# A change to a kernel

A Trainium2 kernel in raw Bass. Each change is traced through the code before it is run; then its result is given, and at the end why.

## The inputs

From the reference program:

~~~python
kernel_name = 'mk_flamingo_gated_d4_seqx_r8_242e2e'
~~~

The reference program's inputs, by name, type and shape:

~~~text
x: float32 [16, 64, 128]
ctx_1024: float32 [16, 64, 128]
fside_Bx16_0: float32 [16, 16]
mask_Bx1xSxS2_ff0: float32 [16, 1, 64, 64]
g_xattn: float32 [4]
g_ffn: float32 [4]
L0_xattn_Wq: float32 [128, 128]
L0_xattn_bq: float32 [128]
L0_xattn_Wk: float32 [128, 128]
L0_xattn_bk: float32 [128]
L0_xattn_Wv: float32 [128, 128]
L0_xattn_bv: float32 [128]
L0_ffn_W1: float32 [512, 128]
L0_ffn_b1: float32 [512]
L0_ffn_W2: float32 [128, 512]
L0_ffn_b2: float32 [128]
L0_ffn_scale: float32 []
L1_xattn_ln1_w: float32 [128]
L1_xattn_ln1_b: float32 [128]
L1_xattn_ln2_w: float32 [128]
L1_xattn_ln2_b: float32 [128]
L1_xattn_Wq: float32 [128, 1024]
L1_xattn_Wkv: float32 [128, 2048]
L1_xattn_Wout: float32 [1024, 128]
L1_ffn_clip_x: float32 [1]
L1_ffn_clip_down: float32 [1]
L1_ffn_w_gate: float32 [352, 128]
L1_ffn_w_up: float32 [352, 128]
L1_ffn_w_down: float32 [128, 352]
L2_xattn_wo_w: float32 [128, 128]
L2_xattn_wo_b: float32 [128]
L2_ffn_router_w: float32 [8, 128]
L2_ffn_gate_w: float32 [8, 352, 128]
L2_ffn_up_w: float32 [8, 352, 128]
L2_ffn_down_w: float32 [8, 128, 352]
L3_xattn_W_Q: float32 [128, 128]
L3_xattn_b_Q: float32 [128]
L3_xattn_W_K: float32 [128, 128]
L3_xattn_b_K: float32 [128]
L3_xattn_W_V: float32 [128, 128]
L3_xattn_b_V: float32 [128]
L3_xattn_W_O: float32 [128, 128]
L3_xattn_b_O: float32 [128]
L3_ffn_w1: float32 [8, 128, 512]
L3_ffn_b1: float32 [8, 512]
L3_ffn_w2: float32 [8, 512, 128]
L3_ffn_b2: float32 [8, 128]
L3_ffn_wr: float32 [128, 8]
L3_ffn_br: float32 [8]
~~~

## The kernel

This version passes the check below. Parts that the changes do not touch are left out, as marked.

~~~python
from contextlib import ExitStack
import concourse.bass as bass
# ... lines 3 to 8 stand in the diff
RMAX = bass.bass_isa.ReduceOp.max
P = 128
B, S = 16, 64
NT = B * S // P
NTOK = B * S
NG, GT = 2, 512
TPG = GT // P
HP, NH = 8, 16
DK = P // NH
D1 = 64
INNER = NH * D1
EPS = 1e-5
QMAX = 127.0
# ... lines 22 to 29 stand in the diff
    shape = list(a.shape)
    shape[axis] = n
    return a.to_broadcast(shape)
def wait_past(eng, sem, n):
    if not isinstance(n, int) or n > 0:
        eng.wait_ge(sem, n)
def within(i):
    return not isinstance(i, int) or 0 <= i < NT
class Chain:
    def __init__(self, eng, sem, base=0):
        self.eng, self.sem, self.n, self.base = eng, sem, 0, base
    def __call__(self, ins):
        self.n += 1
# ... lines 43 to 49 stand in the diff
    with ExitStack() as ctx:
        def sb(name, shape, dt=F32):
            return ctx.enter_context(nc.sbuf_tensor(name, shape, dt))
        def ps(name, shape, dt=F32):
            return ctx.enter_context(nc.psum_tensor(name, shape, dt))
        def sem(name):
            return ctx.enter_context(nc.semaphore(name))
        X = sb("X", [P, NT, P])
        C = sb("C", [P, NT, P])
        ctxT = sb("ctxT", [P, NTOK])
        packed = sb("packed", [P, sum(n for _, n in PACK)])
        place, at = {}, 0
# ... lines 62 to 68 stand in the diff
        TG = sb("TG", [P, 8])
        stats = sb("stats", [P, NT, 6])
# ... lines 71 to 78 left out
        XN = sb("XN", [P, NT, P])
        XNT = sb("XNT", [P, NTOK])
        CT = sb("CT", [P, NTOK])
        wkv0 = sb("wkv0", [P, 2 * P])
        bkv0 = sb("bkv0", [P, 2 * P])
# ... lines 84 to 93 stand in the diff
        wo2 = sb("wo2", [P, P])
        bo2 = sb("bo2", [1, P])
# ... lines 96 to 104 left out
        b2_3 = sb("b2_3", [NE, P])
        QT = sb("QT", [P, HP * P])
        KALL = sb("KALL", [P, HP * P])
        KM = sb("KM", [P, 2, 2048])
# ... lines 109 to 121 left out
        SQ = KM[:, 0, :].rearrange("p (t n) -> p t n", t=NT)
        nt = sb("nt", [P, NT * 32])
        ss = sb("ss", [P, NT * 32])
# ... lines 125 to 131 stand in the diff
        GM = KM[:, 0, :].rearrange("p (c n) -> p c n", n=NTOK)
        FM = sb("FM", [P, FF // 2, P])
# ... lines 134 to 150 left out
        SIL = sb("SIL", [P, 2, GT])
        TMP = sb("TMP", [P, NTOK])
        lg = sb("lg", [P, NT, NE])
        l1st = sb("l1st", [P, NT])
        eq = sb("eq", [P, NT, NE])
# ... lines 156 to 165 stand in the diff
        pD = ps("pD", [P, GT])
        pE = ps("pE", [P, GT])
        pT = pE[:].bitcast(BF16)
        ld_x, ld_c, ld_c0, ld_ctx, ld_l0, ld_l0f, ld_l1, ld_l1f, ld_l2, ld_l3 = [
            sem("ld_" + n) for n in ("x", "context", "consts", "ctx", "l0", "l0f", "l1", "l1f", "l2", "l3")]
        cst = sem("cst")
        zeroed = sem("zeroed")
        tg_ready = sem("tg_ready")
        ln_bn, ln_ch, ln_var, ln_rstd, ln_xn, ln_tr, ln_T = [
            sem("ln_" + n) for n in ("bn", "ch", "var", "rstd", "xn", "tr", "T")]
        dch, ach = sem("dve_chain"), sem("act_chain")
        pch = sem("pool_chain")
        a0 = {n: sem("a0_" + n) for n in ("kv", "kvc", "sq", "ss", "rn", "kvn", "outer", "kvm", "q", "qc", "o", "x")}
        f0 = {n: sem("f0_" + n) for n in ("fac", "ones", "p", "pm", "e", "em", "h", "gelu", "g", "gm", "b2", "o", "x")}
        a1 = {n: sem("a1_" + n) for n in ("q", "qmul", "qadd", "k", "kc", "v", "vc", "ct", "s", "sub", "exp", "ch",
                                          "norm", "tr", "et", "av", "ot", "o", "x")}
        f1 = {n: sem("f1_" + n) for n in ("wb", "wt", "wtc", "sd", "sb", "so", "amax", "all", "ex", "xq", "xt", "xtc",
# ... lines 183 to 198 stand in the diff
                sp.dma_start(dst, A[name]).then_inc(s, 16)
            load(ctxT[:], "ctxT", ld_ctx)
# ... lines 201 to 213 left out
            sp.wait_ge(zeroed, 1)
# ... lines 215 to 219 left out
            for dst, name in ((wo2, "wo2"), (bo2, "bo2"), (amask, "amask"), (rt2, "rt2")):
                load(dst[:], name, ld_l2)
# ... lines 222 to 257 stand in the diff
                    pool.wait_ge(cst, 2)
                pool.tensor_tensor(rstd[:], var[:], mhalf[:, 0:NT], ALU.pow).then_inc(ln_rstd, 1)
# ... lines 260 to 262 left out
            pool.memset(KM[:, 0, :], 0.0).then_inc(zeroed, 1)
            ln(3)
            ln(4)
            def shift(i):
                for h in range(2):
# ... lines 268 to 272 left out
                    for hp in range(4):
                        sh = SH[:, 4 * h + hp, bass.ds(i * 2, 2)]
                        last = pool.tensor_tensor(qt[:, 2 * hp:2 * hp + 2, :], km[:, 2 * hp:2 * hp + 2, :],
# ... lines 276 to 292 left out
            def prep(a, i, k):
# ... lines 294 to 296 left out
                pool.tensor_tensor(KM[:, k, 0:512].rearrange("p (b r s) -> p b r s", b=2, r=4),
                                   bc(a["kall"][:, bass.ds(i * P, P)].rearrange("p (b s) -> p b s", b=2), 2, 4),
                                   bc(bc(qmask, 2, S), 1, 2), ALU.mult).then_inc(s["qk"], 1)
# ... lines 300 to 303 left out
            for n, a in enumerate(ATT):
# ... lines 305 to 312 left out
                with pool.Fori(1, NT // 2) as j:
# ... lines 314 to 319 stand in the diff
            act.wait_ge(ld_c0, 16)
            act.activation(TG[:], gates, ACT.Tanh).then_inc(tg_ready, 1)
            def turned(k, dst, w=None, b=None):
                t = turn_of(k)
                act.wait_ge(ln_tr, 2 * t + 1)
                if w is None:
                    act.copy(dst[:, 0:GT], pB[:, 0, :]).then_inc(ln_T, 1)
                else:
                    act.activation(dst[:, 0:GT], pB[:, 0, :], ACT.Identity, scale=w, bias=b).then_inc(ln_T, 1)
# ... lines 329 to 356 left out
            def keys(i):
                for h in range(2):
                    act.wait_ge(a1["k"], i * 2 + h + 1)
                    for x in range(2):
                        r = slice(64 * x, 64 * x + 64)
                        last = act.copy(km1[r, 4 * h:4 * h + 4, :, x, :],
                                        pB[r, h, :].rearrange("p (h b s) -> p h b s", h=4, b=2))
                    last.then_inc(a1["kc"], 1)
            def values(i):
                for b in range(2):
                    act.wait_ge(a1["v"], i * 2 + b + 1)
                    for x in range(2):
                        r = slice(64 * x, 64 * x + 64)
                        last = act.copy(vm1[r, b, :, 64 * x:64 * x + 64],
                                        pB[r, b, :].rearrange("p (h d) -> p h d", h=HP))
                    last.then_inc(a1["vc"], 1)
            def exps(i):
                act.wait_ge(a1["sub"], i + 1)
                act.activation(E[:], E[:], ACT.Exp, scale=float(D1) ** -0.5).then_inc(a1["exp"], 1)
            def weights(i):
# ... lines 377 to 383 stand in the diff
                    weights(i - 1)
# ... lines 385 to 395 left out
            act.activation(qs[:, 4:6], clips, ACT.Exp, scale=-1.0).then_inc(f1["ex"], 1)
            act.wait_ge(f1["xt"], 1)
            act.copy(XQT[:], pT).then_inc(f1["xtc"], 1)
# ... lines 399 to 406 left out
            for n, a in enumerate(ATT):
# ... lines 408 to 422 left out
                def etx(i):
                    for h in range(2):
                        act.wait_ge(s["tr"], i * 2 + h + 1)
                        act.copy(ET[:, 4 * h:4 * h + 4, :].rearrange("p h q -> p (h q)"), pC[:, h, :]).then_inc(s["et"], 1)
                def otx(i):
                    act.wait_ge(s["otr"], i + 1)
                    act.copy(OT[:, 0, :], pE[:, 0:P]).then_inc(s["ot"], 1)
# ... lines 430 to 438 left out
                with act.Fori(2, NT) as i:
                    step(i)
# ... lines 441 to 477 stand in the diff
            dve.wait_ge(ld_l0, 48)
            for t in range(NT):
                dve.wait_ge(a0["kv"], t + 1)
                dve.tensor_tensor(KV[:, t, :], (pA, pC)[t % 4 // 2][:, t % 2, 0:2 * P], bkv0[:], ALU.add
                                  ).then_inc(a0["kvc"], 1)
            dve.wait_ge(ld_c0, 16)
            dve.tensor_copy(identb[:], ident)
            dve.wait_ge(tg_ready, 1)
            link(dve.tensor_scalar(gdiag[:], bdiag, TG[:, 0:1], None, ALU.mult))
            def stat(t, src):
                dve.bn_stats(stats[:, t, :], src[:, t, :]).then_inc(ln_bn, 1)
            def ln(k, src, dst, turned=None, w=None, b=None):
# ... lines 490 to 497 left out
                dve.tensor_tensor(var[:], m2[:], dd[:], ALU.add).then_inc(ln_var, 1)
# ... lines 499 to 547 left out
            for j, first in enumerate((1, 2, 9, 10)):
                last = dve.tensor_copy(FAC[:, j, :].rearrange("p (k b) -> p k b", k=4),
# ... lines 550 to 558 left out
            for c in range(FF):
                half = slice(64 * (c % 2), 64 * (c % 2) + 64)
                even = pD[half, P:2 * P].rearrange("p (t c) -> p c t", c=4)
                last = dve.tensor_tensor(FM[half, c // 2, :].rearrange("p (k t) -> p k t", k=4),
# ... lines 563 to 565 left out
            dve.tensor_tensor(X[:], X[:], bc(b2g[:], 1, NT), ALU.add).then_inc(f0["b2"], 1)
# ... lines 567 to 596 left out
            def queries(i):
                for h in range(2):
# ... lines 599 to 601 left out
                    for hp in range(4):
                        sl = slice(2 * hp, 2 * hp + 2)
                        last = dve.tensor_tensor(
# ... lines 605 to 669 left out
            dve.tensor_scalar(gsc[:], wsc[:, 0:6], qs[:, 2:3], None, ALU.mult).then_inc(f1["all"], 1)
            for n in range(NG * 3):
# ... lines 672 to 679 left out
                last = dve.tensor_reduce(hmx[:, n:n + 1], hf, AXX, ALU.max, apply_absolute_value=True)
# ... lines 681 to 698 left out
            for n, a in enumerate(ATT):
# ... lines 700 to 704 left out
                for q in range(4):
                    dve.wait_ge(s["v"], q + 1)
                    src = (pD[:], pC[:, 0, :], pC[:, 1, :], pD[:])[q]
                    for w in range(2):
                        last = dve.tensor_scalar(
# ... lines 710 to 727 left out
                def subtract(i):
# ... lines 729 to 745 left out
                def residualx(i):
                    dve.wait_ge(s["o"], i + 1)
                    xt = X[:, i, :]
# ... lines 749 to 772 left out
                with dve.Fori(2, NT) as i:
# ... lines 774 to 840 stand in the diff
                return pe.matmul(o, l, r, start=start, stop=stop, skip_group_check=True)
            def turn(k, src):
                for t in range(NT):
                    pe.wait_ge(ln_xn, NT * k + t + 1)
# ... lines 845 to 874 left out
            for t in range(NT):
                if t % 4 == 0:
                    pe.wait_ge(a0["qc"], t // 4 + 1)
                for b in range(2):
                    c0 = t * P + b * 64
# ... lines 880 to 894 left out
            def hidden(n):
                g, c = n // FF, n % FF
                wait_past(pe, f0["gelu"], n - 1)
                sl = slice(g * GT, g * GT + GT)
                mm(pA[:, n % 2, :], w1_0[:, c * P:c * P + P], XNT[:, sl], stop=False)
                mm(pA[:, n % 2, :], EM[:, c, :], PM[:, sl], start=False).then_inc(f0["h"], 1)
            hidden(0)
            for n in range(NG * FF):
# ... lines 903 to 905 left out
                if n % 2:
                    pe.wait_ge(f0["gelu"], n + 1)
                    wait_past(pe, f0["gm"], n // 2 - 1)
                    sl = slice(g * GT, g * GT + GT)
# ... lines 910 to 977 left out
            def transpose(i):
                pe.wait_ge(a1["norm"], i + 1)
                wait_past(pe, a1["ot"], i * 2)
                for hp in range(HP):
                    ins = pe.transpose(pC[:, hp // 4, (hp % 4) * P:(hp % 4) * P + P], ev1[:, hp, :], ident)
                    if hp % 4 == 3:
                        ins.then_inc(a1["tr"], 1)
# ... lines 985 to 993 left out
            def output(i):
                pe.wait_ge(a1["ot"], i * 2 + 2)
                wait_past(pe, a1["x"], i)
                for hp in range(HP):
                    ins = mm(pD[:, 0:P], OT[:, hp, :], wo1[:, hp, :], start=(hp == 0), stop=(hp == HP - 1))
                ins.then_inc(a1["o"], 1)
# ... lines 1000 to 1025 left out
            for n in range(NG * 3):
                g, c = n // 3, n % 3
                wait_past(pe, f1["h"], n - 1)
                sl = slice(g * GT, g * GT + GT)
# ... lines 1030 to 1038 left out
            for n, a in enumerate(ATT):
# ... lines 1040 to 1044 left out
                else:
                    pe.wait_ge(ld_l3, 128)
                    for g in range(NG):
                        mm(pA[:, g, :], wqk3[:, 0, :], XNT[:, g * GT:g * GT + GT]).then_inc(s["qkv"], 1)
                        mm(pB[:, g, :], wqk3[:, 1, :], ctxT[:, g * GT:g * GT + GT]).then_inc(s["qkv"], 1)
# ... lines 1050 to 1060 left out
                    ins.then_inc(s["v"], 1)
                ev = E[:].rearrange("p (h x) s -> p h (x s)", x=2)
# ... lines 1063 to 1071 stand in the diff
                def turn_output(i):
                    pe.wait_ge(s["on"], i + 1)
                    wait_past(pe, s["ot"], i)
                    pe.transpose(pE[:, 0:P], O[:].rearrange("p h d -> p (h d)"), ident).then_inc(s["otr"], 1)
                def transpose(i):
                    pe.wait_ge(s["exp"], i + 1)
                    wait_past(pe, s["on"], i)
                    wait_past(pe, s["et"], i * 2)
                    for hp in range(HP):
                        ins = pe.transpose(pC[:, hp // 4, (hp % 4) * P:(hp % 4) * P + P], ev[:, hp, :], ident)
                        if hp % 4 == 3:
                            ins.then_inc(s["tr"], 1)
                def output(i):
                    pe.wait_ge(s["ot"], i + 1)
                    wait_past(pe, s["x"], i * (2 if n == 0 else 1))
                    if n == 0:
                        mm(pD[:, 0:P], ones[0:1, :], a["bo"][:], stop=False)
                    mm(pD[:, 0:P], OT[:, 0, :], a["wo"][:], start=(n == 1)).then_inc(s["o"], 1)
# ... lines 1090 to 1110 left out
                with pe.Fori(1, NT // 2) as j:
                    step(j * 2, 0)
# ... lines 1113 to 1120 stand in the diff
                    o = pC[:, 0, t * NE:t * NE + NE]
# ... lines 1122 to 1176 stand in the diff
    from concourse.bass_utils import run_bass_kernel_spmd as run
    v = {k: np.asarray(a) for k, a in inputs.items()}
# ... lines 1179 to 1184 stand in the diff
    small = {
        "ident": np.eye(P, dtype=np.float32),
# ... lines 1187 to 1191 left out
        "qmask": (part[:, None] % 32 // DK == np.arange(4)[None, :]).astype(np.float32),
        "gates": np.broadcast_to(np.stack([v["g_xattn"], v["g_ffn"]], 1).reshape(1, 8), (P, 8)),
# ... lines 1194 to 1199 stand in the diff
        "x": tiles(v["x"]), "ctx": tiles(v["ctx_1024"]), "ctxT": lay(v["ctx_1024"].reshape(NTOK, P).T),
        "tokmask": (part[:, None] % B == tok[None, :] // S).astype(np.float32),
# ... lines 1202 to 1211 left out
        "wg_a": lay(v["L1_ffn_w_gate"][:256].reshape(2, P, P).transpose(1, 0, 2)), "wg_b": lay(v["L1_ffn_w_gate"][256:]),
        "wu_a": lay(v["L1_ffn_w_up"][:256].reshape(2, P, P).transpose(1, 0, 2)), "wu_b": lay(v["L1_ffn_w_up"][256:]),
# ... lines 1214 to 1227 stand in the diff
    out = nc.dram_tensor("out", (B, S, P), F32, kind="ExternalOutput").ap()
    flamingo(nc, A, out)
    r = run(nc, [{"in_" + k: a for k, a in L.items()}], core_ids=[0])
    return r.results[0]["out"]
~~~

## The check

Each version is built for the chip and then run in the instruction-level simulator with its race detector on. The run must end, and the outputs must be finite and agree with the reference within bounds. A version can fail by a data race, a semaphore race, a deadlock, NaN or inf, wrong values, a read of memory that it has not written, or a refusal by the build. The simulator fills memory that was never written with NaN and refuses most reads of bytes that still belong to an earlier tile.

## Change 1, to the kernel above

~~~diff
--- before.py
+++ after.py
@@ -3,6 +3,8 @@
 from concourse import mybir
 F32 = mybir.dt.float32
 BF16 = mybir.dt.bfloat16
+U32 = mybir.dt.uint32
+I32 = mybir.dt.int32
 ALU = mybir.AluOpType
 ACT = mybir.ActivationFunctionType
 AXX = mybir.AxisListType.X
@@ -22,8 +24,10 @@
 ROUND = 1.5 * 2.0 ** 23
 NE = 8
 I2, I3 = 352, 512
-CH2 = [(0, 128), (128, 128), (256, 96)]
-CH3 = [(c * 128, 128) for c in range(4)]
+NSLOT = NT + NE - 1
+FIRST = 3
+EXP2 = (2 * 3 * P, 3 * P)
+EXP3 = (4 * P + 4, 4 * P)
 FF = 4
 def bc(ap, axis, n):
     a = ap.unsqueeze(axis)
@@ -43,7 +47,7 @@
         ins.then_inc(self.sem, 1)
         self.eng.wait_ge(self.sem, self.n + self.base)
 PACK = [("ident", P), ("bdiag", P), ("hmask", NH), ("par", 2), ("erank", NE), ("gates", 8), ("lnw", 4), ("bq0", 1),
-        ("bqk3", 2), ("clips", 2), ("lscale", 1), ("kmask", 4), ("qmask", 4)]
+        ("bqk3", 2), ("clips", 2), ("lscale", 1), ("kmask", 4), ("qmask", 4), ("before", P), ("tileno", NSLOT)]
 LNS = ["ctx", "l0x", "l0f", "l1a", "l1b", "l1f", "l2x", "l2f", "l3x", "l3f"]
 TURNED = [n for n in LNS if n not in ("l1a", "l1f")]
 def flamingo(nc, A, out):
@@ -62,7 +66,7 @@
         for name, n in PACK:
             place[name] = packed[:, at:at + n]
             at += n
-        ident, bdiag, hmask, par, erank, gates, lnw, bq0, bqk3, clips, lscale, kmask, qmask = [place[n] for n, _ in PACK]
+        ident, bdiag, hmask, par, erank, gates, lnw, bq0, bqk3, clips, lscale, kmask, qmask, before, tileno = [place[n] for n, _ in PACK]
         identb = sb("identb", [P, P], BF16)
         tokmask = sb("tokmask", [P, NTOK])
         ones = sb("ones", [P, P])
@@ -84,10 +88,11 @@
         wq0 = sb("wq0", [P, P])
         w1_0 = sb("w1_0", [P, FF * P])
         w2_0 = sb("w2_0", [P, FF, P])
-        wq1 = sb("wq1", [P, INNER])
-        wk1 = sb("wk1", [P, INNER])
-        wv1 = sb("wv1", [P, 2, INNER // 2])
-        wo1 = sb("wo1", [P, HP, P])
+        WALL = sb("WALL", [P, NE * sum(EXP2)])
+        wq1 = WALL[:, 0:INNER]
+        wk1 = WALL[:, INNER:2 * INNER]
+        wv1 = WALL[:, 2 * INNER:3 * INNER].rearrange("p (x n) -> p x n", x=2)
+        wo1 = WALL[:, 3 * INNER:4 * INNER].rearrange("p (h n) -> p h n", h=HP)
         SH = sb("SH", [P, HP, B])
         SC = sb("SC", [P, HP, B])
         WR = sb("WR", [P, 9, P])
@@ -125,7 +130,7 @@
         rn = sb("rn", [P, NT * 32])
         KVM = VALL[:].rearrange("p b h n -> p (b h n)")[:, 0:NT * 2 * P].rearrange("p (t b n) -> p t b n", t=NT, b=2)
         gdiag = sb("gdiag", [P, P])
-        HT = sb("HT", [P, FF, NTOK])
+        HT = WALL[:, 4 * INNER:4 * INNER + FF * NTOK].rearrange("p (c n) -> p c n", c=FF)
         FAC = sb("FAC", [P, 4, 64])
         PM = sb("PM", [65, NTOK])
         EM = sb("EM", [65, 4, P])
@@ -156,10 +161,23 @@
         mg = sb("mg", [P, NT, NE])
         gate3 = sb("gate3", [P, NT])
         mgT = CT[0:NE, :]
-        HB = HT[:, 0:2, :].rearrange("p a (b n) -> p (a b) n", n=GT)
-        wA = [sb(f"wA{k}", [P, 2 * I2]) for k in range(2)]
-        wB = [sb(f"wB{k}", [P, 4]) for k in range(2)]
-        wD = [sb(f"wD{k}", [P, 4, P]) for k in range(2)]
+        ends = sb("ends", [P, 3, 4 + NE])
+        count = sb("count", [P, NE])
+        starts = sb("starts", [P, NE])
+        slotf = sb("slotf", [P, NT])
+        slot = sb("slot", [P, NT], U32)
+        past = sb("past", [P, NSLOT, NE])
+        tef = sb("tef", [P, NSLOT])
+        te = sb("te", [P, NSLOT], I32)
+        flat = KM[:].rearrange("p a n -> p (a n)")
+        XS = flat[:, 0:2 * P].rearrange("p (r d) -> p r d", r=2)
+        HB = flat[:, 2 * P:2 * P + 2 * GT].rearrange("p (r n) -> p r n", r=2)
+        XST = sb("XST", [P, 2, P])
+        YS = sb("YS", [P, 2, P])
+        WST = sb("WST", [P, 2, sum(EXP2)])
+        zeros = WST[:, 0, 0:NT * P]
+        xslots = nc.dram_tensor("xslots", (NSLOT * P, P), F32, kind="Internal").ap()
+        yslots = nc.dram_tensor("yslots", (NSLOT * P, P), F32, kind="Internal").ap()
         pAB = ps("pAB", [P, 4, GT])
         pA, pB = pAB[:, 0:2, :], pAB[:, 2:4, :]
         pC = ps("pC", [P, 2, GT])
@@ -183,16 +201,20 @@
                                           "gu", "silu", "h", "hamax", "hall", "hq", "o", "x")}
         names = ["v", "vc", "qk", "vs", "s", "sub", "exp", "ch", "rc", "tr", "et", "av", "on", "otr", "ot", "o", "x"]
         ax = [{n: sem(f"a{k}_" + n) for n in names + more} for k, more in ((2, ["vones", "read"]), (3, ["qkv", "qkvc"]))]
-        names = ["lg", "mg", "w0", "w1", "up", "act", "dn", "acc"]
-        fx = [{n: sem(f"f{k}_" + n) for n in names + more}
-              for k, more in ((2, ["h"]), (3, ["d", "ex", "mt", "mtc", "b", "b2"]))]
+        fx = {n: sem("fx_" + n) for n in (
+            "blank",
+            "lg", "eq", "slot", "te",
+            "d", "ex", "mg", "mt", "mtc", "b", "b2",
+            "sent", "x0", "x1", "all",
+            "tr", "xt", "wa", "wd", "up", "act", "h", "dn", "yc",
+            "y0", "y1", "g0", "g1", "acc")}
         stored = sem("stored")
         block = ctx.enter_context(nc.Block())
         def turn_of(k):
             return TURNED.index(LNS[k])
         ATT = [dict(s=ax[0], qall=XNT, kall=ctxT, wo=wo2, bo=bo2, scale=1.0, masked=True, free="read"),
                dict(s=ax[1], qall=QT, kall=KALL, wo=wo3, bo=bo3, scale=float(DK) ** -0.5, masked=False, free="sub")]
-        MOE = [dict(s=fx[0], chunks=CH2, tg=5), dict(s=fx[1], chunks=CH3, tg=7)]
+        MOE = [dict(cols=EXP2, nch=3), dict(cols=EXP3, nch=4)]
         @block.sync
         def _(sp):
             def load(dst, name, s):
@@ -222,36 +244,51 @@
             for dst, name in ((wqk3, "wqk3"), (wv3, "wv3"), (bv3, "bv3"), (wo3, "wo3"), (bo3, "bo3"),
                               (rt3, "rt3"), (br3, "br3"), (b2_3, "b2_3")):
                 load(dst[:], name, ld_l3)
-            def expert2(e, k):
-                w = fx[0][f"w{k}"]
-                sp.dma_start(wA[k][:, 0:I2], A["gw2"][e, :, :]).then_inc(w, 16)
-                sp.dma_start(wA[k][:, I2:2 * I2], A["uw2"][e, :, :]).then_inc(w, 16)
-                sp.dma_start(wD[k][:, 0:2, :], A["dw2"][e, 0:256, :].rearrange("(c p) n -> p c n", p=P)).then_inc(w, 16)
-                sp.dma_start(wD[k][0:96, 2, :], A["dw2"][e, 256:I2, :]).then_inc(w, 16)
-            def expert3(e, k):
-                w = fx[1][f"w{k}"]
-                sp.dma_start(wA[k][:, 0:I3], A["w13"][e, :, :]).then_inc(w, 16)
-                sp.dma_start(wB[k][:], A["b1_3"][e, :, :]).then_inc(w, 16)
-                sp.dma_start(wD[k][:, :, :], A["w23"][e, :, :].rearrange("(c p) n -> p c n", p=P)).then_inc(w, 16)
-            for fetch, s, units in ((expert2, fx[0], NG * 3), (expert3, fx[1], NG * 4)):
-                if s is fx[1]:
-                    sp.wait_ge(fx[0]["dn"], NE * NG * 3)
-                fetch(0, 0)
-                fetch(1, 1)
-                with sp.Fori(1, NE // 2) as j:
-                    for k in range(2):
-                        sp.wait_ge(s["dn"], j * (2 * units) - units * (1 - k))
-                        fetch(j * 2 + k, k)
+            sp.wait_ge(zeroed, 3)
+            sp.dma_start(xslots[0:NTOK, :].rearrange("(p k) d -> p (k d)", p=P), zeros).then_inc(fx["blank"], 16)
+            rest = NSLOT - NT
+            sp.dma_start(xslots[NTOK:, :].rearrange("(p k) d -> p (k d)", p=P), zeros[:, 0:rest * P]).then_inc(fx["blank"], 16)
+            for n, name in enumerate(("w2all", "w3all")):
+                if n == 0:
+                    sp.wait_ge(f1["o"], 2)
+                else:
+                    sp.wait_ge(fx["wd"], NSLOT)
+                width = NE * sum(MOE[n]["cols"])
+                sp.dma_start(WALL[:, 0:width], A[name]).then_inc(fx["all"], 16)
+                def fetch(k, r):
+                    wait_past(sp, fx["tr"], k + (n * NSLOT - 1))
+                    sp.dma_start(XS[:, r, :], xslots[bass.ds(k * P, P), :]).then_inc(fx[f"x{r}"], 16)
+                def send(k, r):
+                    sp.wait_ge(fx["yc"], k + (n * NSLOT + 1))
+                    sp.dma_start(yslots[bass.ds(k * P, P), :], YS[:, r, :]).then_inc(fx[f"y{r}"], 16)
+                def round_of(k, r):
+                    if not isinstance(k, int) or k + 3 < NSLOT:
+                        fetch(k + 3, 1 - r)
+                    if not isinstance(k, int) or k > 0:
+                        send(k - 1, 1 - r)
+                sp.wait_ge(fx["sent"], (n + 1) * NT * 16)
+                for k in range(3):
+                    fetch(k, k % 2)
+                for k in range(FIRST):
+                    round_of(k, k % 2)
+                with sp.Fori(0, (NSLOT - FIRST) // 2 - 2) as j:
+                    for i in range(2):
+                        round_of(j * 2 + (FIRST + i), (FIRST + i) % 2)
+                for k in range(NSLOT - 4, NSLOT):
+                    round_of(k, k % 2)
+                send(NSLOT - 1, (NSLOT - 1) % 2)
             out_v = out.rearrange("b s d -> (b s) d").rearrange("(t p) d -> p t d", p=P)
-            sp.wait_ge(fx[1]["acc"], NE * NG)
-            sp.dma_start(out_v, X[:]).then_inc(stored, 16)
-            sp.wait_ge(stored, 16)
+            for g in range(NG):
+                sp.wait_ge(fx["acc"], NG + g + 1)
+                sp.dma_start(out_v[:, TPG * g:TPG * g + TPG, :], X[:, TPG * g:TPG * g + TPG, :]).then_inc(stored, 16)
+            sp.wait_ge(stored, NG * 16)
         @block.gpsimd
         def _(pool):
             pool.memset(ones[:], 1.0).then_inc(cst, 1)
             pool.memset(mhalf[:], -0.5).then_inc(cst, 1)
             pool.memset(WR[:], 0.0).then_inc(zeroed, 1)
             pool.memset(VM[:], 0.0).then_inc(zeroed, 1)
+            pool.memset(zeros, 0.0).then_inc(zeroed, 1)
             def ln(k):
                 pool.wait_ge(ln_var, k + 1)
                 if k == 0:
@@ -314,6 +351,34 @@
                     for k in range(2):
                         prep(a, j * 2 + k, k)
                 ln(7 + 2 * n)
+                if n == 0:
+                    pool.wait_ge(fx["blank"], 32)
+                pool.wait_ge(ln_xn, NT * (8 + 2 * n))
+                pool.wait_ge(fx["slot"], n + 1)
+                for t in range(NT):
+                    pool.indirect_dma_start(xslots, bass.IndirectOffsetOnAxis(slot[:, t:t + 1], 0), XN[:, t, :], None
+                                            ).then_inc(fx["sent"], 16)
+                pool.wait_ge(fx["te"], n + 1)
+                pool.wait_ge(fx["all"], 16 * (n + 1))
+                first, second = MOE[n]["cols"]
+                wide = first + second
+                def weights(k, r):
+                    e = pool.value_load(te[0:1, bass.ds(k, 1)], min_val=0, max_val=NE - 1)
+                    wait_past(pool, fx["act"], k + (n * NSLOT - 1))
+                    pool.tensor_copy(WST[:, r, 0:first], WALL[:, bass.ds(e * wide, first)]).then_inc(fx["wa"], 1)
+                    wait_past(pool, fx["dn"], k + (n * NSLOT - 1))
+                    pool.tensor_copy(WST[:, r, first:wide], WALL[:, bass.ds(e * wide + first, second)]
+                                     ).then_inc(fx["wd"], 1)
+                for k in range(FIRST):
+                    weights(k, k % 2)
+                with pool.Fori(0, (NSLOT - FIRST) // 2) as j:
+                    for i in range(2):
+                        weights(j * 2 + (FIRST + i), (FIRST + i) % 2)
+                pool.wait_ge(fx["y0"], (n + 1) * 16 * ((NSLOT + 1) // 2))
+                pool.wait_ge(fx["y1"], (n + 1) * 16 * (NSLOT // 2))
+                for t in range(NT):
+                    pool.indirect_dma_start(XN[:, t, :], None, yslots, bass.IndirectOffsetOnAxis(slot[:, t:t + 1], 0)
+                                            ).then_inc(fx[f"g{t // TPG}"], 16)
         @block.scalar
         def _(act):
             act.preload_act_table(ACT.Exp)
@@ -377,7 +442,7 @@
                 for h in range(2):
                     act.wait_ge(a1["tr"], i * 2 + h + 1)
                     act.copy(ET[:, 4 * h:4 * h + 4, :].rearrange("p h q -> p (h q)"), pC[:, h, :]).then_inc(a1["et"], 1)
-            act.wait_ge(zeroed, 3)
+            act.wait_ge(zeroed, 4)
             def step(i):
                 if within(i - 1):
                     values(i - 1)
@@ -441,37 +506,32 @@
                 step(NT)
                 step(NT + 1)
                 m = MOE[n]
-                s = m["s"]
                 turned(7 + 2 * n, XNT)
                 if n == 0:
                     act.preload_act_table(ACT.Silu)
                 else:
-                    act.wait_ge(s["d"], 1)
-                    act.activation(gate3[:], gate3[:], ACT.Exp).then_inc(s["ex"], 1)
-                    act.wait_ge(s["mt"], 1)
-                    act.copy(mgT[:, 0:GT], pC[0:NE, 0, :]).then_inc(s["mtc"], 1)
-                    act.copy(mgT[:, GT:], pC[0:NE, 1, :]).then_inc(s["mtc"], 1)
+                    act.wait_ge(fx["d"], 1)
+                    act.activation(gate3[:], gate3[:], ACT.Exp).then_inc(fx["ex"], 1)
+                    act.wait_ge(fx["mt"], 1)
+                    act.copy(mgT[:, 0:GT], pC[0:NE, 0, :]).then_inc(fx["mtc"], 1)
+                    act.copy(mgT[:, GT:], pC[0:NE, 1, :]).then_inc(fx["mtc"], 1)
                     act.preload_act_table(ACT.Gelu)
-                nch = len(m["chunks"])
-                units = 2 * NG * nch
-                def experts(j):
-                    for u in range(units):
-                        c = u % nch
-                        w = m["chunks"][c][1]
-                        act.wait_ge(s["up"], j * units + u + 1)
-                        if n == 0:
-                            if u >= 2:
-                                act.wait_ge(s["h"], j * units + u - 1)
-                            act.activation(SIL[0:w, u % 2, :], pA[0:w, u % 2, :], ACT.Silu).then_inc(s["act"], 1)
-                        else:
-                            src = (pA, pB)[u % 4 // 2][:, u % 2, :]
-                            if u >= 4:
-                                act.wait_ge(s["dn"], j * units + u - 3)
-                            b1 = wB[u // (NG * nch)][:, c:c + 1]
-                            act.activation(HB[:, u % 4, :], src, ACT.Gelu, bias=b1).then_inc(s["act"], 1)
-                experts(0)
-                with act.Fori(1, NE // 2) as j:
-                    experts(j)
+                def hidden(k, r):
+                    act.wait_ge(fx["up"], k + (n * NSLOT + 1))
+                    if n == 0:
+                        wait_past(act, fx["h"], k - 1)
+                        act.activation(SIL[:, r, 0:3 * P], pA[:, r, 0:3 * P], ACT.Silu).then_inc(fx["act"], 1)
+                    else:
+                        wait_past(act, fx["dn"], k + (NSLOT - 1))
+                        for c in range(4):
+                            last = act.activation(HB[:, r, c * P:c * P + P], pA[:, r, c * P:c * P + P], ACT.Gelu,
+                                                  bias=WST[:, r, 4 * P + c:4 * P + c + 1])
+                        last.then_inc(fx["act"], 1)
+                for k in range(FIRST):
+                    hidden(k, k % 2)
+                with act.Fori(0, (NSLOT - FIRST) // 2) as j:
+                    for i in range(2):
+                        hidden(j * 2 + (FIRST + i), (FIRST + i) % 2)
         @block.vector
         def _(dve):
             link = Chain(dve, dch)
@@ -774,67 +834,86 @@
                     step(i)
                 step(NT)
                 step(NT + 1)
-                m = MOE[n]
-                s = m["s"]
                 ln(7 + 2 * n, X, XN, XNT)
-                dve.wait_ge(s["lg"], 1)
+                dve.wait_ge(fx["lg"], 2 * n + 1)
                 link(dve.tensor_copy(lg[:].rearrange("p t e -> p (t e)"), pC[:, 0, 0:NT * NE]))
                 link(dve.tensor_reduce(l1st[:], lg[:], AXX, ALU.max))
                 link(dve.tensor_tensor(eq[:], lg[:], bc(l1st[:], 2, NE), ALU.is_equal))
                 link(dve.tensor_tensor(eq[:], eq[:], bc(erank, 1, NT), ALU.mult))
                 link(dve.tensor_reduce(gate3[:], eq[:], AXX, ALU.max))
-                link(dve.tensor_tensor(eq[:], eq[:], bc(gate3[:], 2, NE), ALU.is_equal))
-                if n == 0:
-                    dve.tensor_scalar(mg[:], eq[:], TG[:, 5:6], None, ALU.mult).then_inc(s["mg"], 1)
-                else:
+                dve.tensor_tensor(eq[:], eq[:], bc(gate3[:], 2, NE), ALU.is_equal).then_inc(fx["eq"], 1)
+                dve.wait_ge(fx["eq"], n + 1)
+                if n == 1:
                     link(dve.tensor_scalar(mg[:], eq[:], -3e38, None, ALU.mult))
                     link(dve.tensor_tensor(mg[:], mg[:], lg[:], ALU.add))
                     link(dve.tensor_reduce(gate3[:], mg[:], AXX, ALU.max))
-                    dve.tensor_tensor(gate3[:], gate3[:], l1st[:], ALU.subtract).then_inc(s["d"], 1)
-                    dve.wait_ge(s["ex"], 1)
+                    dve.tensor_tensor(gate3[:], gate3[:], l1st[:], ALU.subtract).then_inc(fx["d"], 1)
+                dve.wait_ge(fx["lg"], 2 * n + 2)
+                ranks = pC[:, 1, 0:NT * NE].rearrange("p (t e) -> p t e", e=NE)
+                link(dve.tensor_scalar(count[:], pC[:, 1, NT * NE:(NT + 1) * NE], 1.0 / P, (P / 2 - 0.5) / P,
+                                       ALU.mult, ALU.add))
+                link(dve.tensor_scalar(ends[:, 0, 4:], count[:], ROUND, -ROUND, ALU.add, ALU.add))
+                link(dve.tensor_tensor(ends[:, 1, 4:], ends[:, 0, 4:], ends[:, 0, 3:3 + NE], ALU.add))
+                link(dve.tensor_tensor(ends[:, 2, 4:], ends[:, 1, 4:], ends[:, 1, 2:2 + NE], ALU.add))
+                link(dve.tensor_tensor(ends[:, 1, 4:], ends[:, 2, 4:], ends[:, 2, 0:NE], ALU.add))
+                link(dve.tensor_tensor(starts[:], ends[:, 1, 4:], ends[:, 0, 4:], ALU.subtract))
+                link(dve.scalar_tensor_tensor(mg[:], bc(starts[:], 1, NT), float(P), ranks, ALU.mult, ALU.add))
+                link(dve.tensor_tensor(mg[:], mg[:], eq[:], ALU.mult))
+                link(dve.tensor_reduce(slotf[:], mg[:], AXX, ALU.add))
+                dve.tensor_copy(slot[:], slotf[:]).then_inc(fx["slot"], 1)
+                link(dve.tensor_tensor(past[:], bc(ends[:, 1, 4:], 1, NSLOT), bc(tileno, 2, NE), ALU.is_le))
+                link(dve.tensor_reduce(tef[:], past[:], AXX, ALU.add))
+                dve.tensor_scalar(te[:], tef[:], NE - 1.0, None, ALU.min).then_inc(fx["te"], 1)
+                if n == 1:
+                    dve.wait_ge(fx["ex"], 1)
                     link(dve.tensor_scalar(gate3[:], gate3[:], 1.0, None, ALU.add))
                     link(dve.reciprocal(gate3[:], gate3[:]))
                     link(dve.tensor_scalar(gate3[:], gate3[:], TG[:, 7:8], None, ALU.mult))
-                    dve.tensor_tensor(mg[:], eq[:], bc(gate3[:], 2, NE), ALU.mult).then_inc(s["mg"], 1)
+                    dve.tensor_tensor(mg[:], eq[:], bc(gate3[:], 2, NE), ALU.mult).then_inc(fx["mg"], 1)
                     for g in range(NG):
-                        dve.wait_ge(s["b"], g + 1)
+                        dve.wait_ge(fx["b"], g + 1)
                         xg = X[:, TPG * g:TPG * g + TPG, :].rearrange("p t d -> p (t d)")
-                        dve.tensor_tensor(xg, pD[:] if g == 0 else pC[:, 0, :], xg, ALU.add).then_inc(s["b2"], 1)
-                    dve.wait_ge(s["b2"], 2)
-                dve.wait_ge(s["mg"], 1)
-                nch = len(m["chunks"])
-                units = 2 * NG * nch
-                def experts(j):
-                    for u in range(units):
-                        ee, g, c = u // (NG * nch), u // nch % NG, u % nch
-                        w = m["chunks"][c][1]
-                        if n == 0:
-                            dve.wait_ge(s["act"], j * units + u + 1)
-                            if u >= 2:
-                                dve.wait_ge(s["dn"], j * units + u - 1)
-                            dve.tensor_tensor(HB[0:w, u % 2, :], pB[0:w, u % 2, :], SIL[0:w, u % 2, :], ALU.mult
-                                              ).then_inc(s["h"], 1)
-                        if u % nch == 0 and u > 0:
-                            gather(j, u - nch)
-                    gather(j, units - nch)
-                def gather(j, u):
-                    ee, g = u // (NG * nch), u // nch % NG
-                    dve.wait_ge(s["dn"], j * units + u + nch)
-                    if not (isinstance(j, int) and ee == 0):
-                        dve.wait_ge(s["acc"], j * 4 + ee * 2 + g - 1)
-                    for t in range(TPG):
-                        tt = g * TPG + t
-                        xt = X[:, tt, :]
-                        gt = mg[:].rearrange("p t e -> p (t e)")[:, bass.ds(j * 2 + (tt * NE + ee), 1)]
-                        last = dve.scalar_tensor_tensor(xt, pC[:, g, t * P:t * P + P], gt, xt, ALU.mult, ALU.add)
-                    last.then_inc(s["acc"], 1)
-                experts(0)
-                with dve.Fori(1, NE // 2) as j:
-                    experts(j)
-                dve.wait_ge(s["acc"], NE * NG)
-                if n == 0:
-                    for t in range(NT):
-                        stat(t, X)
+                        dve.tensor_tensor(xg, (pD, pE)[g][:], xg, ALU.add).then_inc(fx["b2"], 1)
+                    dve.wait_ge(fx["b2"], 2)
+                def slots(k, r):
+                    dve.wait_ge(fx["tr"], k + (n * NSLOT + 1))
+                    wait_past(dve, fx["up"], k + (n * NSLOT - 1))
+                    dve.tensor_copy(XST[:, r, :], (pD, pE)[r][:, 0:P]).then_inc(fx["xt"], 1)
+                def product(k, r):
+                    dve.wait_ge(fx["act"], k + (n * NSLOT + 1))
+                    wait_past(dve, fx["dn"], k + (n * NSLOT - 1))
+                    dve.tensor_tensor(HB[:, r, 0:3 * P], pB[:, r, 0:3 * P], SIL[:, r, 0:3 * P], ALU.mult
+                                      ).then_inc(fx["h"], 1)
+                def output(k, r):
+                    dve.wait_ge(fx["dn"], k + (n * NSLOT + 1))
+                    wait_past(dve, fx[f"y{r}"], k * 8 + (16 * n * (NSLOT // 2 + 1 - r) - 8 * r))
+                    dve.tensor_copy(YS[:, r, :], pC[:, r, 0:P]).then_inc(fx["yc"], 1)
+                def round_of(k, r):
+                    if not isinstance(k, int) or k + 1 < NSLOT:
+                        slots(k + 1, 1 - r)
+                    if n == 0:
+                        product(k, r)
+                    if not isinstance(k, int) or k > 0:
+                        output(k - 1, 1 - r)
+                slots(0, 0)
+                for k in range(FIRST):
+                    round_of(k, k % 2)
+                with dve.Fori(0, (NSLOT - FIRST) // 2 - 1) as j:
+                    for i in range(2):
+                        round_of(j * 2 + (FIRST + i), (FIRST + i) % 2)
+                for k in range(NSLOT - 2, NSLOT):
+                    round_of(k, k % 2)
+                output(NSLOT - 1, (NSLOT - 1) % 2)
+                for g in range(NG):
+                    dve.wait_ge(fx[f"g{g}"], (n + 1) * 16 * TPG)
+                    for t in range(TPG * g, TPG * g + TPG):
+                        gt = TG[:, 5:6] if n == 0 else gate3[:, t:t + 1]
+                        last = dve.scalar_tensor_tensor(X[:, t, :], XN[:, t, :], gt, X[:, t, :], ALU.mult, ALU.add)
+                    last.then_inc(fx["acc"], 1)
+                    if n == 0:
+                        dve.wait_ge(fx["acc"], g + 1)
+                        for t in range(TPG * g, TPG * g + TPG):
+                            stat(t, X)
         @block.tensor
         def _(pe):
             def mm(o, l, r, start=True, stop=True):
@@ -1063,9 +1142,9 @@
                 def score(i, k):
                     pe.wait_ge(s["qk"], i + 1)
                     wait_past(pe, s[a["free"]], i)
-                    for b in range(2):
-                        for q in range(4):
-                            rows = slice(32 * q, 32 * q + 32)
+                    for q in range(4):
+                        rows = slice(32 * q, 32 * q + 32)
+                        for b in range(2):
                             ins = mm(pAB[64 * b:64 * b + 64, q, 0:256], QS[rows, k, 64 * b:64 * b + 64],
                                      KM[rows, k, b * 256:b * 256 + 256])
                     ins.then_inc(s["s"], 1)
@@ -1113,8 +1192,6 @@
                     step(j * 2 + 1, 1)
                 step(NT, 0)
                 step(NT + 1, 1)
-                m = MOE[n]
-                s = m["s"]
                 turn(7 + 2 * n, XN)
                 turned(7 + 2 * n)
                 for t in range(NT):
@@ -1122,55 +1199,67 @@
                     ins = mm(o, XNT[:, t * P:t * P + P], (rt2 if n == 0 else rt3)[:], stop=(n == 0))
                     if n == 1:
                         ins = mm(o, ones[0:1, :], br3[:], start=False)
-                ins.then_inc(s["lg"], 1)
-                pe.wait_ge(s["mg"], 1)
+                ins.then_inc(fx["lg"], 1)
+                pe.wait_ge(fx["eq"], n + 1)
+                ranks = pC[:, 1, 0:(NT + 1) * NE].rearrange("p (t e) -> p t e", e=NE)
+                mm(ranks[:, 0:NT, :], before, eq[:], stop=False)
+                for t in range(NT):
+                    ins = mm(ranks[:, t + 1:, :], ones[:], bc(eq[:, t, :], 1, NT - t), start=False, stop=(t == NT - 1))
+                ins.then_inc(fx["lg"], 1)
                 if n == 1:
+                    pe.wait_ge(fx["mg"], 1)
                     for t in range(NT):
                         ins = pe.transpose(pC[0:NE, t // 4, (t % 4) * P:(t % 4) * P + P], mg[:, t, :], ident)
-                    ins.then_inc(s["mt"], 1)
-                    pe.wait_ge(s["mtc"], 2)
+                    ins.then_inc(fx["mt"], 1)
+                    pe.wait_ge(fx["mtc"], 2)
                     for t in range(NT):
-                        o = (pD[:] if t < 4 else pC[:, 0, :])[:, (t % 4) * P:(t % 4) * P + P]
+                        o = (pD, pE)[t // 4][:, (t % 4) * P:(t % 4) * P + P]
                         ins = mm(o, mgT[:, t * P:t * P + P], b2_3[:])
                         if t % 4 == 3:
-                            ins.then_inc(s["b"], 1)
-                nch = len(m["chunks"])
-                units = 2 * NG * nch
-                depth = 2 if n == 0 else 4
-                def up(j, u):
-                    ee, g, c = u // (NG * nch), u // nch % NG, u % nch
-                    c0, w = m["chunks"][c]
-                    if u % (NG * nch) == 0:
-                        pe.wait_ge(s[f"w{ee}"], (j + 1) * (64 if n == 0 else 48))
-                    sl = slice(g * GT, g * GT + GT)
-                    if u >= depth:
-                        pe.wait_ge(s["h"] if n == 0 else s["act"], j * units + u - depth + 1)
+                            ins.then_inc(fx["b"], 1)
+                    pe.wait_ge(fx["b2"], 2)
+                nch = MOE[n]["nch"]
+                arrivals = ((NSLOT + 1) // 2, NSLOT // 2)
+                first = MOE[n]["cols"][0]
+                def slots(k, r):
+                    pe.wait_ge(fx[f"x{r}"], k * 8 + (16 - 8 * r + 16 * n * arrivals[r]))
+                    wait_past(pe, fx["xt"], k + (n * NSLOT - 1))
+                    pe.transpose((pD, pE)[r][:, 0:P], XS[:, r, :], ident).then_inc(fx["tr"], 1)
+                def up(k, r):
+                    pe.wait_ge(fx["xt"], k + (n * NSLOT + 1))
+                    pe.wait_ge(fx["wa"], k + (n * NSLOT + 1))
                     if n == 0:
-                        mm(pA[0:w, u % 2, :], wA[ee][:, c0:c0 + w], XNT[:, sl])
-                        mm(pB[0:w, u % 2, :], wA[ee][:, I2 + c0:I2 + c0 + w], XNT[:, sl]).then_inc(s["up"], 1)
+                        wait_past(pe, fx["h"], k - 1)
                     else:
-                        mm((pA, pB)[u % 4 // 2][:, u % 2, :], wA[ee][:, c0:c0 + w], XNT[:, sl]).then_inc(s["up"], 1)
-                def down(j, u):
-                    ee, g, c = u // (NG * nch), u // nch % NG, u % nch
-                    w = m["chunks"][c][1]
-                    if c == 0 and not (isinstance(j, int) and ee == 0):
-                        pe.wait_ge(s["acc"], j * 4 + ee * 2 + g - 1)
-                    if n == 1 and c == 0 and isinstance(j, int) and ee == 0 and g == 0:
-                        pe.wait_ge(s["b2"], 2)
-                    pe.wait_ge(s["h"] if n == 0 else s["act"], j * units + u + 1)
-                    for t in range(TPG):
-                        ins = mm(pC[:, g, t * P:t * P + P], HB[0:w, u % depth, t * P:t * P + P], wD[ee][0:w, c, :],
-                                 start=(c == 0 and t == 0), stop=(c == nch - 1))
-                    ins.then_inc(s["dn"], 1)
-                def experts(j):
-                    up(j, 0)
-                    for u in range(units):
-                        if u + 1 < units:
-                            up(j, u + 1)
-                        down(j, u)
-                experts(0)
-                with pe.Fori(1, NE // 2) as j:
-                    experts(j)
+                        wait_past(pe, fx["act"], k + (NSLOT - 1))
+                    for a in range(2 - n):
+                        for c in range(nch):
+                            ins = mm((pA, pB)[a][:, r, c * P:c * P + P],
+                                     WST[:, r, (a * nch + c) * P:(a * nch + c) * P + P], XST[:, r, :])
+                    ins.then_inc(fx["up"], 1)
+                def down(k, r):
+                    pe.wait_ge(fx["act"] if n == 1 else fx["h"], k + (n * NSLOT + 1))
+                    pe.wait_ge(fx["wd"], k + (n * NSLOT + 1))
+                    wait_past(pe, fx["yc"], k + (n * NSLOT - 1))
+                    for c in range(nch):
+                        w = WST[:, r, first + c * P:first + c * P + P]
+                        ins = mm(pC[:, r, 0:P], HB[:, r, c * P:c * P + P], w, start=(c == 0), stop=(c == nch - 1))
+                    ins.then_inc(fx["dn"], 1)
+                def round_of(k, r):
+                    up(k, r)
+                    if not isinstance(k, int) or k + 1 < NSLOT:
+                        slots(k + 1, 1 - r)
+                    if not isinstance(k, int) or k > 0:
+                        down(k - 1, 1 - r)
+                slots(0, 0)
+                for k in range(FIRST):
+                    round_of(k, k % 2)
+                with pe.Fori(0, (NSLOT - FIRST) // 2 - 1) as j:
+                    for i in range(2):
+                        round_of(j * 2 + (FIRST + i), (FIRST + i) % 2)
+                for k in range(NSLOT - 2, NSLOT):
+                    round_of(k, k % 2)
+                down(NSLOT - 1, (NSLOT - 1) % 2)
 def kernel(**inputs):
     import numpy as np
     import concourse.bacc as bacc
@@ -1179,6 +1268,14 @@
     lay = np.ascontiguousarray
     def tiles(a):
         return lay(a.reshape(NT, P, -1).transpose(1, 0, 2))
+    def padded(a, axis):
+        shape = list(a.shape)
+        shape[axis] = 3 * P - I2
+        return np.concatenate([a, np.zeros(shape, np.float32)], axis)
+    def chunks(a):
+        return a.reshape(NE, -1, P, P).transpose(0, 2, 1, 3).reshape(NE, P, -1)
+    def experts(a):
+        return lay(a.transpose(1, 0, 2).reshape(P, -1))
     part = np.arange(P)
     tok = np.arange(NTOK)
     side = v["fside_Bx16_0"].T.reshape(HP, 2, B).transpose(1, 0, 2)
@@ -1194,6 +1291,8 @@
         "lnw": np.stack([v["L1_xattn_ln1_w"], v["L1_xattn_ln1_b"], v["L1_xattn_ln2_w"], v["L1_xattn_ln2_b"]], 1),
         "bq0": v["L0_xattn_bq"][:, None], "bqk3": np.stack([v["L3_xattn_b_Q"], v["L3_xattn_b_K"]], 1),
         "clips": np.broadcast_to(np.concatenate([v["L1_ffn_clip_x"], v["L1_ffn_clip_down"]])[None], (P, 2)),
+        "before": (part[:, None] < part[None, :]).astype(np.float32),
+        "tileno": np.broadcast_to(np.arange(NSLOT, dtype=np.float32), (P, NSLOT)),
         "lscale": np.broadcast_to(v["L0_ffn_scale"].reshape(1, 1), (P, 1)),
     }
     L = {
@@ -1214,14 +1313,16 @@
         "wd": lay(v["L1_ffn_w_down"]),
         "wo2": lay(v["L2_xattn_wo_w"].T), "bo2": lay(v["L2_xattn_wo_b"][None]),
         "amask": tiles(v["mask_Bx1xSxS2_ff0"]), "rt2": lay(v["L2_ffn_router_w"].T),
-        "gw2": lay(v["L2_ffn_gate_w"].transpose(0, 2, 1)), "uw2": lay(v["L2_ffn_up_w"].transpose(0, 2, 1)),
-        "dw2": lay(v["L2_ffn_down_w"].transpose(0, 2, 1)),
+        "w2all": experts(np.concatenate([padded(v["L2_ffn_gate_w"].transpose(0, 2, 1), 2),
+                                         padded(v["L2_ffn_up_w"].transpose(0, 2, 1), 2),
+                                         chunks(padded(v["L2_ffn_down_w"].transpose(0, 2, 1), 1))], 2)),
         "wqk3": lay(np.stack([v["L3_xattn_W_Q"], v["L3_xattn_W_K"]], 1)),
         "wv3": lay(v["L3_xattn_W_V"]), "bv3": lay(v["L3_xattn_b_V"][None]),
         "wo3": lay(v["L3_xattn_W_O"]), "bo3": lay(np.broadcast_to(v["L3_xattn_b_O"][None], (P, P))),
         "rt3": lay(v["L3_ffn_wr"]), "br3": lay(v["L3_ffn_br"][None]),
-        "b1_3": lay(v["L3_ffn_b1"].reshape(NE, 4, P).transpose(0, 2, 1)), "b2_3": lay(v["L3_ffn_b2"]),
-        "w13": lay(v["L3_ffn_w1"]), "w23": lay(v["L3_ffn_w2"]),
+        "w3all": experts(np.concatenate([v["L3_ffn_w1"], v["L3_ffn_b1"].reshape(NE, 4, P).transpose(0, 2, 1),
+                                         chunks(v["L3_ffn_w2"])], 2)),
+        "b2_3": lay(v["L3_ffn_b2"]),
     }
     nc = bacc.Bacc("TRN2", target_bir_lowering=False, num_devices=1)
     A = {k: nc.dram_tensor("in_" + k, a.shape, F32, kind="ExternalInput").ap() for k, a in L.items()}
~~~

### Trace

1. Hunks in order.
- Constants: adds U32, I32, NSLOT = 8+8-1 = 15, FIRST = 3, EXP2 = (768, 384), EXP3 = (516, 512). PACK gains `before` and `tileno`.
- SBUF: `WALL` (9216 floats) hosts wq1, wk1, wv1, wo1 and HT. The old wA, wB, wD go. New are `ends` [P,3,12], count, starts, slotf, slot, past, tef, te, XST, YS and WST; XS and HB are views of KM; DRAM xslots and yslots.
- Semaphores: one `fx` dictionary for both MoE layers.
- Sync: blanks xslots, loads WALL, fetches tiles, sends results, stores by group.
- Pool: one more memset (`zeros`), scatter, weight copies, gather.
- Scalar: zeroed wait 3 to 4, new `hidden`.
- Vector: routing arithmetic, slots, product, output, final add.
- Tensor: score loop order swapped, rank matmuls, slots/up/down.
- Host: packed expert weights, `before`, `tileno`.

2. WALL extents. wq1 to wo1 cover columns 0..4095 and HT 4096..8191, within 9216. Layer 3 needs 8*1028 = 8224. The load for n=0 waits `f1["o"], 2`. The last readers of HT in layer 1 are in lines left out, so that wait cannot be fully checked here. For n=1 it waits `fx["wd"], NSLOT`, which is Pool's fifteenth second-half copy. Both halves of each copy read WALL, and the last increment stands for all reads.

3. Zeroed count. Pool increments for WR, VM, zeros and KM, four in total. Scalar's `wait_ge(zeroed, 4)` matches, and sync's `wait_ge(zeroed, 3)` comes after the zeros memset. `zeros` is WST row 0, columns 0..1023 of 1152. The first weight copy into WST follows `pool.wait_ge(fx["blank"], 32)`, so the blanking DMAs have read it.

4. Rank matmuls. Bank pC[:,1] takes `mm(ranks[:, 0:NT, :], before, eq[:], stop=False)` with start, clearing the whole bank's bits and covering blocks 0..7. For t=0 the next covers blocks 1..8 without start. Block 8 has clear bits and is overwritten; blocks 1..7 accumulate. For t=7 only block 8 is added to. Block 8 thus holds the total per expert, as `count` expects. PE waits `fx["eq"], n + 1` before these writes, and DVE waits `fx["lg"], 2 * n + 2` before reading. `lg` increments twice per layer: 1, 2, then 3, 4. This holds.

5. Tile count. `count*(1/128) + 63.5/128`, then adding ROUND and -ROUND, gives the ceiling of count/128: count 0 gives 0.496, which becomes 0; count 1 gives 0.504, which becomes 1; count 128 gives 1.496, which becomes 1. The result goes to `ends[:, 0, 4:]`, columns 4..11 of row 0.

6. The scan over experts follows: `link(dve.tensor_tensor(ends[:, 1, 4:], ends[:, 0, 4:], ends[:, 0, 3:3 + NE], ALU.add))`. The third operand spans columns 3..10 of row 0. Who writes column 3? `ends` is a new name, `ends = sb("ends", [P, 3, 4 + NE])`, so no untouched or left-out line can address it. Every mention in the diff is:
- write of `ends[:, 0, 4:]`;
- write of `ends[:, 1, 4:]`, reading row 0 columns 3..10;
- write of `ends[:, 2, 4:]`, reading `ends[:, 1, 2:2 + NE]`, row 1 columns 2..9;
- write of `ends[:, 1, 4:]`, reading `ends[:, 2, 0:NE]`, row 2 columns 0..7;
- reads of `ends[:, 1, 4:]`.

Every write starts at column 4. The padding, columns 0..3 of each row, is meant to be zero for a shifted prefix sum, yet none of Pool's five memsets (ones, mhalf, WR, VM, zeros), nor the KM one, touches it.

7. Could `ends` alias a buffer written earlier? It is its own `nc.sbuf_tensor` entered in the ExitStack that holds every tensor to the end, so its bytes belong to nothing else. Column 3 of row 0 is therefore never-written memory at the first read, in n = 0, on every schedule. With the NaN fill, expert 0's end becomes NaN. Row 2 then takes row 1's columns 2, 3 and 4, and the last add spreads the fill to all eight. `starts`, `mg` and `slotf` follow, and the uint32 `slot` offsets of the scatter are meaningless.

8. Does anything fail sooner? At build time, the new operands are checked. `slot` is U32 written by a cast copy in SBUF; `te` is I32 written by a min; `value_load` reads te[0:1]. Pool operands are all in SBUF or DRAM. The HB, XS and WST slices start on fp32 boundaries. Each matmul output is at most 512 columns in one bank. `score` only swaps two loops: q outer, b inner writes the same regions with the same start flags. In bank q the two b outputs are on partitions 0..63 and 64..127, different quadrants, so neither clears the other's bits. SBUF growth is a few KiB and the total cannot be formed from the print.

9. Fetch and send counts. `fetch(k)` waits tr >= k-1, so tile k-2 in the same XS row has been transposed. PE's wait on x{r} is k*8+16-8r: k=0 gives 16, k=1 gives 16, k=2 gives 32, k=14 gives 128, equal to eight arrivals; the n=1 base is 128 or 112. Only one DMA per parity is in flight, so the counts are unambiguous. `output(k)` waits y{r} at k*8-8r: k=2 gives 16, k=3 gives 16, k=14 gives 112, after seven sends.

10. Loops. Sync rounds are 0..2, four Fori trips for 3..10, then 11..14, where only 11 fetches tile 14. PE and DVE: 0..2, five trips for 3..12, then 13 and 14. Pool and Scalar: six trips for 3..14. In round k sync waits tr >= k+2, met by PE's `slots(k+1)` in its own round k, and then yc >= k, met by DVE's output(k-1). PE's `down(k-1)` waits yc >= k-2. No cycle appears.

11. PSUM banks. `slots` uses pD and pE by parity, `up` uses pA[r] and pB[r], `down` uses pC[r]. Rewrites of pD/pE wait xt, of pA/pB wait h or act, and of pC wait yc. For n=0 the first `down` writes pC[:,0] after `h`, which DVE issues after its linked reads of the ranks. No race appears before the routing arithmetic.

12. Forecast. The certain fault is step 6: padding of `ends` is read without ever being written, in the first MoE layer, before any scatter or tile loop runs. NaN offsets or outputs would only be its consequences, so the read of unwritten memory ranks first. A NaN report is the nearest alternative name for the same fault. The unseen readers of HT are a smaller and unproved risk.

Verdict before the run: it reads memory that it has not written, or goes out of bounds (chance of passing: 4 in 100).

### Result

The version read memory that it had not written, or went out of bounds.

~~~text
RuntimeError: Attempt to read data for sbuf tensor ends (id: 92) accessed memory that's partially uninitialized
~~~

## Trying a fix

Steps 6 and 7 found this fault: the message's `ends` is the [P, 3, 12] tensor whose columns 0 to 3 no line writes. A repair needs zeros there, ordered before row 0's first shifted read; a linked memset on the Vector engine, its only user, supplies both.

~~~diff
--- before.py
+++ after.py
@@ -850,4 +850,5 @@
                     dve.tensor_tensor(gate3[:], gate3[:], l1st[:], ALU.subtract).then_inc(fx["d"], 1)
                 dve.wait_ge(fx["lg"], 2 * n + 2)
+                link(dve.memset(ends[:], 0.0))
                 ranks = pC[:, 1, 0:NT * NE].rearrange("p (t e) -> p t e", e=NE)
                 link(dve.tensor_scalar(count[:], pC[:, 1, NT * NE:(NT + 1) * NE], 1.0 / P, (P / 2 - 0.5) / P,
~~~

The linked memset completes before the first read of `ends`, so every shifted operand finds zeros before column 4. In the second pass it follows the linked last reader, `past`, so it races with nothing. It adds one count to the Vector chain per layer, as the neighbouring links do, and no space. The main risk is a second fault in the scatter, the dynamic weight copies or the tile loops, none of which the failed run reached. Chance of passing: 75 in 100.

The patched version passed the check.

The pass confirms the cause: the added lines only zero `ends` in order, and with them the check found no second fault in the scatter, weight copies or tile loops. The patched version was not run on a chip. The patch cures the fault and gives up no part of the change. Only its second memset is superfluous, because later writes start at column 4. One linked memset before the Vector engine's `for n, a in enumerate(ATT):` would also serve.

## Why change 1 failed

The deciding rule is the checker's refusal of unwritten bytes, stated under "The check". That the padding must be zero comes from the arithmetic of the shifted prefix sum. Before the change nothing needed this protection: `ends` did not exist, and each expert ran over all tokens with no computed offsets.

A chip would be harmed too (not run): whatever those bytes held would enter the expert ends, then `starts`, `slot` and `te`, unless it happened to be zero.

The trace in hindsight. The forecast was right. Step 6 decided it by listing every write of `ends` and finding that all start at column 4. Its list of "every mention" leaves out the read of `ends[:, 0, 4:]` that forms `starts`; that read touches no padding, so nothing turns on it. Step 7 is false in "the last add spreads the fill to all eight": row 2 columns 4, 5 and 6 are spoiled, so the last add spoils columns 4..10, seven ends. Column 11 adds row 2 columns 11 and 7, which use only written values, and stays finite. The spoiled slots follow all the same, since the fill times a zero of `eq` is still NaN. Step 2 rested on left-out readers of HT, and step 8 on an SBUF total that was never formed. The patched version's pass shows that the build found space and the simulator raised no race.

To carry over. When a new buffer holds a shifted prefix sum, compare the lowest column each shifted slice reads with the lowest column any line writes, and find the line that zeroes the padding between them.
